# Ordering of the scalar engine's query one-hot construction in the attention edge phase

A Trainium2 kernel in raw Bass, reviewed for correctness before it was run.

## The reference

~~~python
import numpy as np
import jax
import jax.numpy as jnp
def _softmax(x, axis=-1):
    return jax.nn.softmax(x, axis=axis)
def _gelu(x):
    return jax.nn.gelu(x, approximate=True)
def _silu(x):
    return jax.nn.silu(x)
def _sigmoid(x):
    return jax.nn.sigmoid(x)
def _layernorm(x, axis=-1, eps=1e-05):
    m = jnp.mean(x, axis=axis, keepdims=True)
    v = jnp.var(x, axis=axis, keepdims=True)
    return (x - m) / jnp.sqrt(v + eps)
def _scatter_add(tgt, idx, src, axis=0):
    return tgt.at[idx].add(src)
def _segment_sum(src, seg, n):
    return jax.ops.segment_sum(src, seg, n)
kernel_name = 'mk_gnn_ffn_d2_gnn_r32_8d2dfb'
def setup_inputs(seed: int=0):
    np.random.seed(seed)
    _w = jnp.asarray
    def _rec_inputs():
        import jax
        import jax.numpy as jnp
        _gk = jax.random.key(seed)
        x = -0.0006008 + 1.001 * jax.random.normal(jax.random.fold_in(_gk, 1), (3125, 256), jnp.float32)
        src = jax.random.randint(jax.random.fold_in(_gk, 2), (50000,), 0, 3125, jnp.int32)
        dst = jnp.minimum((3125 * jax.random.uniform(jax.random.fold_in(_gk, 3), (50000,)) ** 2.0).astype(jnp.int32), 99999)
        _o = jnp.argsort(dst, stable=True)
        src = src[_o]
        dst = dst[_o]
        edge_attr_64 = 0.000151818 + 1.00006 * jax.random.normal(jax.random.fold_in(_gk, 12), (50000, 64), jnp.float32)
        edge_weight = jax.random.uniform(jax.random.fold_in(_gk, 14), (50000,), jnp.float32, 0.0, 0.999998)
        return (x, src, dst, edge_attr_64, edge_weight)
    x, src, dst, edge_attr_64, edge_weight = _rec_inputs()
    def _L0_gnn_setup():
        import jax, jax.numpy as jnp
        import numpy as np
        import math
        HIDDEN = 256
        NUM_GAUSSIANS = 64
        NUM_FILTERS = 256
        CUTOFF = 1.0
        COSINE_OFFSET = 0.0
        N_NODES = 10000
        N_EDGES = 10000
        def ssp(x):
            return jax.nn.softplus(x) - jnp.log(2.0).astype(x.dtype)
        key = jax.random.key(seed)
        ks = jax.random.split(key, 12)
        def xavier(k, fan_out, fan_in):
            a = math.sqrt(6.0 / (fan_in + fan_out))
            return jax.random.uniform(k, (fan_out, fan_in), jnp.float32, -a, a)
        x = jax.random.normal(ks[0], (N_NODES, HIDDEN), jnp.float32)
        ji_pairs = jax.random.randint(ks[1], (2, N_EDGES), 0, N_NODES, jnp.int64)
        e_ji = jax.random.uniform(ks[2], (N_EDGES,), jnp.float32)
        e_ji_basis = jax.random.normal(ks[3], (N_EDGES, NUM_GAUSSIANS), jnp.float32)
        return {'x': x, 'ji_pairs': ji_pairs, 'e_ji': e_ji, 'e_ji_basis': e_ji_basis, 'fw1': xavier(ks[4], NUM_FILTERS, NUM_GAUSSIANS), 'fb1': jnp.zeros((NUM_FILTERS,), jnp.float32), 'fw2': xavier(ks[5], NUM_FILTERS, NUM_FILTERS), 'fb2': jnp.zeros((NUM_FILTERS,), jnp.float32), 'w1': xavier(ks[6], NUM_FILTERS, HIDDEN), 'w2': xavier(ks[7], HIDDEN, NUM_FILTERS), 'b2': jnp.zeros((HIDDEN,), jnp.float32), 'w3': xavier(ks[8], HIDDEN, HIDDEN), 'b3': jnp.zeros((HIDDEN,), jnp.float32)}
    _L0_gnn_all = _L0_gnn_setup()
    _L0_gnn_in = {k: v for k, v in _L0_gnn_all.items() if k in ('fw1', 'fb1', 'fw2', 'fb2', 'w1', 'w2', 'b2', 'w3', 'b3')}
    del _L0_gnn_all
    def _L0_ffn_setup():
        import jax, jax.numpy as jnp
        import numpy as np
        NUM_EXPERTS = 8
        TOP_K = 2
        B, S, D = (8, 256, 256)
        def _moe(tokens, router_w, w1, b1, w2, b2):
            N = tokens.shape[0]
            E = router_w.shape[0]
            logits = tokens.astype(jnp.float32) @ router_w.astype(jnp.float32).T
            probs = jax.nn.softmax(logits, axis=-1)
            rw, re = jax.lax.top_k(probs, TOP_K)
            if TOP_K > 1:
                rw = rw / jnp.maximum(rw.sum(-1, keepdims=True), 1e-12)
            rw = rw.astype(tokens.dtype)
            combine = jnp.zeros((N, E), tokens.dtype).at[jnp.arange(N)[:, None], re].set(rw)
            out = tokens
            for e in range(E):
                h = jax.nn.gelu(tokens @ w1[e] + b1[e], approximate=False)
                y = h @ w2[e] + b2[e]
                out = out + combine[:, e:e + 1] * y
            return out
        key = jax.random.key(seed)
        ks = jax.random.split(key, 4)
        scale = 1.0 / np.sqrt(D).astype(np.float32)
        return {'input_embeddings': jax.random.normal(ks[0], (B, S, D), jnp.float32), 'router_w': jax.random.normal(ks[1], (NUM_EXPERTS, D), jnp.float32) * scale, 'w1': jax.random.normal(ks[2], (NUM_EXPERTS, D, D), jnp.float32) * scale, 'b1': jnp.zeros((NUM_EXPERTS, D), jnp.float32), 'w2': jax.random.normal(ks[3], (NUM_EXPERTS, D, D), jnp.float32) * scale, 'b2': jnp.zeros((NUM_EXPERTS, D), jnp.float32)}
    _L0_ffn_all = _L0_ffn_setup()
    _L0_ffn_in = {k: v for k, v in _L0_ffn_all.items() if k in ('router_w', 'w1', 'b1', 'w2', 'b2')}
    del _L0_ffn_all
    def _L1_gnn_setup():
        import jax, jax.numpy as jnp
        import numpy as np
        N = 50000
        E = 25000
        DIM = 256
        H = 8
        DH = DIM // H
        SCALE = DH ** (-0.5)
        key = jax.random.key(seed)
        ks = jax.random.split(key, 7)
        h = jax.random.normal(ks[0], (N, DIM), dtype=jnp.float32)
        src = jax.random.randint(ks[1], (E,), 0, N, dtype=jnp.int32)
        dst = jax.random.randint(ks[2], (E,), 0, N, dtype=jnp.int32)
        W_qkv = jax.random.normal(ks[3], (DIM, 3 * DIM), dtype=jnp.float32) * DIM ** (-0.5)
        b_qkv = jnp.zeros((3 * DIM,), dtype=jnp.float32)
        W_out = jax.random.normal(ks[4], (DIM, DIM), dtype=jnp.float32) * DIM ** (-0.5)
        b_out = jnp.zeros((DIM,), dtype=jnp.float32)
        return {'h': h, 'src': src, 'dst': dst, 'W_qkv': W_qkv, 'b_qkv': b_qkv, 'W_out': W_out, 'b_out': b_out}
    _L1_gnn_all = _L1_gnn_setup()
    _L1_gnn_in = {k: v for k, v in _L1_gnn_all.items() if k in ('W_qkv', 'b_qkv', 'W_out', 'b_out')}
    del _L1_gnn_all
    def _L1_ffn_setup():
        import jax, jax.numpy as jnp
        import numpy as np
        B, S, D = (8, 128, 256)
        H = 4 * D
        CAPACITY = 0.5
        key = jax.random.key(seed)
        ks = jax.random.split(key, 6)
        x = jax.random.normal(ks[0], (B, S, D), dtype=jnp.float32)
        attention_mask = jnp.zeros((B, 1, 1, S), dtype=jnp.float32)
        wr = jax.random.normal(ks[1], (D, 1), dtype=jnp.float32) * 0.02
        br = jnp.zeros((1,), dtype=jnp.float32)
        w1 = jax.random.normal(ks[2], (D, H), dtype=jnp.float32) * 0.02
        b1 = jnp.zeros((H,), dtype=jnp.float32)
        w2 = jax.random.normal(ks[3], (H, D), dtype=jnp.float32) * 0.02
        b2 = jnp.zeros((D,), dtype=jnp.float32)
        return {'x': x, 'attention_mask': attention_mask, 'wr': wr, 'br': br, 'w1': w1, 'b1': b1, 'w2': w2, 'b2': b2}
    _L1_ffn_all = _L1_ffn_setup()
    _L1_ffn_in = {k: v for k, v in _L1_ffn_all.items() if k in ('attention_mask', 'wr', 'br', 'w1', 'b1', 'w2', 'b2')}
    del _L1_ffn_all
    return {'x': x, 'src': src, 'dst': dst, 'edge_attr_64': edge_attr_64, 'edge_weight': edge_weight, 'L0_gnn_fw1': _L0_gnn_in['fw1'], 'L0_gnn_fb1': _L0_gnn_in['fb1'], 'L0_gnn_fw2': _L0_gnn_in['fw2'], 'L0_gnn_fb2': _L0_gnn_in['fb2'], 'L0_gnn_w1': _L0_gnn_in['w1'], 'L0_gnn_w2': _L0_gnn_in['w2'], 'L0_gnn_b2': _L0_gnn_in['b2'], 'L0_gnn_w3': _L0_gnn_in['w3'], 'L0_gnn_b3': _L0_gnn_in['b3'], 'L0_ffn_router_w': _L0_ffn_in['router_w'], 'L0_ffn_w1': _L0_ffn_in['w1'], 'L0_ffn_b1': _L0_ffn_in['b1'], 'L0_ffn_w2': _L0_ffn_in['w2'], 'L0_ffn_b2': _L0_ffn_in['b2'], 'L1_gnn_W_qkv': _L1_gnn_in['W_qkv'], 'L1_gnn_b_qkv': _L1_gnn_in['b_qkv'], 'L1_gnn_W_out': _L1_gnn_in['W_out'], 'L1_gnn_b_out': _L1_gnn_in['b_out'], 'L1_ffn_attention_mask': _L1_ffn_in['attention_mask'], 'L1_ffn_wr': _L1_ffn_in['wr'], 'L1_ffn_br': _L1_ffn_in['br'], 'L1_ffn_w1': _L1_ffn_in['w1'], 'L1_ffn_b1': _L1_ffn_in['b1'], 'L1_ffn_w2': _L1_ffn_in['w2'], 'L1_ffn_b2': _L1_ffn_in['b2']}
def reference(x, src, dst, edge_attr_64, edge_weight, L0_gnn_fw1, L0_gnn_fb1, L0_gnn_fw2, L0_gnn_fb2, L0_gnn_w1, L0_gnn_w2, L0_gnn_b2, L0_gnn_w3, L0_gnn_b3, L0_ffn_router_w, L0_ffn_w1, L0_ffn_b1, L0_ffn_w2, L0_ffn_b2, L1_gnn_W_qkv, L1_gnn_b_qkv, L1_gnn_W_out, L1_gnn_b_out, L1_ffn_attention_mask, L1_ffn_wr, L1_ffn_br, L1_ffn_w1, L1_ffn_b1, L1_ffn_w2, L1_ffn_b2):
    import jax
    import jax.numpy as jnp
    def _L0_gnn_ref(x, ji_pairs, e_ji, e_ji_basis, fw1, fb1, fw2, fb2, w1, w2, b2, w3, b3):
        import jax, jax.numpy as jnp
        import numpy as np
        import math
        HIDDEN = 256
        NUM_GAUSSIANS = 64
        NUM_FILTERS = 256
        CUTOFF = 1.0
        COSINE_OFFSET = 0.0
        N_NODES = 10000
        N_EDGES = 10000
        def ssp(x):
            return jax.nn.softplus(x) - jnp.log(2.0).astype(x.dtype)
        pi = jnp.asarray(math.pi, x.dtype)
        C = 0.25 * (jnp.cos((e_ji - COSINE_OFFSET) * pi / (CUTOFF - COSINE_OFFSET)) + 1.0)
        W = ssp(e_ji_basis @ fw1.T + fb1) @ fw2.T + fb2
        W = W * C[:, None]
        h = x @ w1.T
        src, dst = (ji_pairs[0], ji_pairs[1])
        msg = h[src] * W
        agg = jax.ops.segment_sum(msg, dst, num_segments=x.shape[0])
        out = agg @ w2.T + b2
        out = ssp(out) @ w3.T + b3
        return out
    def _L0_ffn_ref(input_embeddings, router_w, w1, b1, w2, b2):
        import jax, jax.numpy as jnp
        import numpy as np
        NUM_EXPERTS = 8
        TOP_K = 2
        B, S, D = (8, 256, 256)
        def _moe(tokens, router_w, w1, b1, w2, b2):
            N = tokens.shape[0]
            E = router_w.shape[0]
            logits = tokens.astype(jnp.float32) @ router_w.astype(jnp.float32).T
            probs = jax.nn.softmax(logits, axis=-1)
            rw, re = jax.lax.top_k(probs, TOP_K)
            if TOP_K > 1:
                rw = rw / jnp.maximum(rw.sum(-1, keepdims=True), 1e-12)
            rw = rw.astype(tokens.dtype)
            combine = jnp.zeros((N, E), tokens.dtype).at[jnp.arange(N)[:, None], re].set(rw)
            out = tokens
            for e in range(E):
                h = jax.nn.gelu(tokens @ w1[e] + b1[e], approximate=False)
                y = h @ w2[e] + b2[e]
                out = out + combine[:, e:e + 1] * y
            return out
        b, s, d = input_embeddings.shape
        tokens = input_embeddings.reshape(b * s, d)
        return _moe(tokens, router_w, w1, b1, w2, b2).reshape(b, s, d)
    def _L1_gnn_ref(h, src, dst, W_qkv, b_qkv, W_out, b_out):
        import jax, jax.numpy as jnp
        import numpy as np
        N = 50000
        E = 25000
        DIM = 256
        H = 8
        DH = DIM // H
        SCALE = DH ** (-0.5)
        n = h.shape[0]
        qkv = (h @ W_qkv + b_qkv).reshape(n, 3, H, DH)
        q, k, v = (qkv[:, 0], qkv[:, 1], qkv[:, 2])
        score = jnp.einsum('ehd,ehd->eh', q[dst], k[src]) * SCALE
        mx = jax.ops.segment_max(score, dst, num_segments=n)
        ex = jnp.exp(score - mx[dst])
        denom = jax.ops.segment_sum(ex, dst, num_segments=n)
        attn = ex / denom[dst]
        msg = attn[:, :, None] * v[src]
        h_new = jax.ops.segment_sum(msg, dst, num_segments=n)
        h_out = jnp.transpose(h_new, (0, 2, 1)).reshape(n, DIM)
        return (h_out + h) @ W_out + b_out
    def _L1_ffn_ref(x, attention_mask, wr, br, w1, b1, w2, b2):
        import jax, jax.numpy as jnp
        import numpy as np
        B, S, D = (8, 128, 256)
        H = 4 * D
        CAPACITY = 0.5
        b, s, d = x.shape
        weights = (jnp.einsum('bsd,do->bso', x, wr) + br)[..., 0]
        k = max(1, int(CAPACITY * s))
        kk = k - 1 if k > 1 else 1
        _, idx = jax.lax.top_k(weights, k)
        sel_idx = idx[:, :kk]
        sel = jnp.take_along_axis(x, sel_idx[:, :, None], axis=1)
        h = jax.nn.gelu(jnp.einsum('bkd,dh->bkh', sel, w1) + b1)
        y = jnp.einsum('bkh,hd->bkd', h, w2) + b2
        w_sel = jnp.take_along_axis(weights, sel_idx, axis=1)
        y = y * w_sel[..., None]
        batch_idx = jnp.arange(b)[:, None]
        processed = jnp.zeros_like(x).at[batch_idx, sel_idx].set(y)
        return processed + x
    edge_index = jnp.stack([src, dst])
    x = x + _L0_gnn_ref(_layernorm(x, axis=-1), edge_index, edge_weight, edge_attr_64, L0_gnn_fw1, L0_gnn_fb1, L0_gnn_fw2, L0_gnn_fb2, L0_gnn_w1, L0_gnn_w2, L0_gnn_b2, L0_gnn_w3, L0_gnn_b3)
    x = x + _L0_ffn_ref(_layernorm(x, axis=-1)[None], L0_ffn_router_w, L0_ffn_w1, L0_ffn_b1, L0_ffn_w2, L0_ffn_b2)[0]
    x = x + _L1_gnn_ref(_layernorm(x, axis=-1), src, dst, L1_gnn_W_qkv, L1_gnn_b_qkv, L1_gnn_W_out, L1_gnn_b_out)
    x = x + _L1_ffn_ref(_layernorm(x, axis=-1)[None], L1_ffn_attention_mask, L1_ffn_wr, L1_ffn_br, L1_ffn_w1, L1_ffn_b1, L1_ffn_w2, L1_ffn_b2)[0]
    return x
_drawn_inputs = setup_inputs
def setup_inputs(seed=0):
    import zlib
    import numpy as np
    out = dict(_drawn_inputs(seed))
    spreads = {'L0_gnn_fb1': (0.0, 0.1),
     'L0_gnn_fb2': (0.0, 0.1),
     'L0_gnn_b2': (0.0, 0.1),
     'L0_gnn_b3': (0.0, 0.1),
     'L0_ffn_b1': (0.0, 0.316),
     'L0_ffn_b2': (0.0, 0.1),
     'L1_gnn_b_qkv': (0.0, 0.1),
     'L1_gnn_b_out': (0.0, 0.1),
     'L1_ffn_b1': (0.0, 0.8),
     'L1_ffn_b2': (0.0, 0.8)}
    factors = {'L1_ffn_wr': 6.587, 'L1_ffn_w1': 8.0, 'L1_ffn_w2': 7.474}
    for name, (base, spread) in spreads.items():
        noise = np.random.default_rng([zlib.crc32(name.encode()), seed]).standard_normal(out[name].shape)
        drawn = base * np.exp(spread * noise) if base else spread * noise
        out[name] = jnp.asarray(drawn.astype(out[name].dtype))
    for name, factor in factors.items():
        out[name] = (out[name] * factor).astype(out[name].dtype)
    return out
~~~

## The kernel before

This version failed with a data race:

~~~text
RaceCondition: Single-core race (core 0)
WRITE(a_apart) without proper synchronization with prior op READ(a_apart) which is Activation instruction #1264, but this WRITE is only synchronized with Activation instructions through #1263.
Prior Instruction I-17694 : ACT Activation out=[dt.float32@x_set+5120:[[6400, 128], [1, 512]]] in=[dt.float32@a_apart_set:[[512, 128], [1, 512]], 1, -1, 0] func=ActivationFunctionType.Relu  update:S[a_spread]++1
Current Instruction I-17698 : ACT Activation out=[dt.float32@a_apart_set:[[512, 128], [1, 256]]] in=[dt.int32@a_to_set+512:[[1024, 128], [1, 256]], dt.float32@node_id_set+4:[[448, 128], [1, 1]], -1, 0] func=ActivationFunctionType.Abs  update:S[a_apart]++1
~~~

Parts that the change does not touch are left out, as marked.

~~~python
from contextlib import ExitStack
import numpy as np
import concourse.bass as bass
from concourse import mybir
F32 = mybir.dt.float32
F32R = mybir.dt.float32r
I32 = mybir.dt.int32
ALU = mybir.AluOpType
ACT = mybir.ActivationFunctionType
AX = mybir.AxisListType
P = 128
N, D, E = 3125, 256, 50000
KC = D // P
NW = -(-N // P)
NP = NW * P
GT = 5
NG = NW // GT
GN = GT * P
HALF = GN // 2
CT = 2
TE = CT * P
NT = -(-(E + 1) // TE)
EP = NT * TE
NI = NT + NW - 1
NC = NI * CT
RT, RC = 98, 2
GA = 64
IG = 4
JG = IG // CT
NIG = NC // IG
H, DH = 8, 32
SCALE = DH ** -0.5
CH = 16
CI = -(-NC // CH)
NCP = CI * CH
CE = CI * P
NCH = NCP // CH
BIG = 3.0e38
NEG = -1.0e30
LN2 = float(np.log(np.float32(2.0)))
EPS = 1e-5
NEXP = 8
TOPK = 2
HF = 4 * D
KEEP = N // 2 - 1
SP_CAP = 80.0
ROW = D + 2 * NEXP
TILE = 2 * P
REGION = NP + TILE
NTILE = (TOPK * NP + NEXP * (TILE - 1)) // TILE
assert JG == 2 and NW % GT == 0 and RT * RC == NT and NI % JG == 0 and RT <= P
class Core:
    def __init__(self, nc):
# ... lines 54 to 57 left out
    def sb(self, name, shape, dt=F32, scope=None):
        return (scope or self.keep).enter_context(self.nc.sbuf_tensor(name, shape, dt))
    def ps(self, name, shape, dt=F32, scope=None):
        return (scope or self.keep).enter_context(self.nc.psum_tensor(name, shape, dt))
    def sem(self, name):
        kind = name.rsplit("_", 1)[-1]
        if not kind.endswith("gate"):
            self.phase_sems.append(self.nc.alloc_semaphore(name=name))
            return self.phase_sems[-1]
        if kind not in self.gates:
            self.gates[kind] = self.keep.enter_context(self.nc.semaphore(kind))
# ... lines 69 to 87 left out
def prepare(c, A):
# ... lines 89 to 100 left out
    with ExitStack() as s:
# ... lines 102 to 126 left out
        with nc.Block() as block:
# ... lines 128 to 145 left out
            def _(dve):
# ... lines 147 to 159 left out
                v.tensor_copy(c.t_row[:, :], t_all[0:1, :]).then_inc(s_pick, 1)
                v.tensor_tensor(c.g_row[:, :], w_all[0:1, 0:NI:JG], w_all[0:1, 1:NI:JG], ALU.add).then_inc(s_pick, 1)
                for k in range(RC):
                    v.tensor_scalar(pick[:, k, :], t_all[0:RT, :], tcol[:, k:k + 1], None, ALU.is_equal).then_inc(s_pick, 1)
# ... lines 164 to 205 left out
class Group:
    COUNT, UNROLL = NIG, 8
# ... lines 208 to 212 left out
class Window:
    COUNT, UNROLL = NW, GT
# ... lines 215 to 246 left out
def item_values(eng, g, row, most):
    return [eng.value_load(row[0:1, bass.ds(g.n * JG + j, 1)], min_val=0, max_val=most) for j in range(JG)]
def item_windows(eng, c, n):
    both = eng.value_load(c.g_row[0:1, bass.ds(n, 1)], min_val=0, max_val=2 * (NW - 1))
# ... lines 251 to 284 left out
def source_features(c, A):
    nc = c.nc
    with ExitStack() as s:
# ... lines 288 to 300 left out
        s_w, s_t, s_xT, s_h, s_ho, s_st = (c.sem("n0_" + n) for n in ("weights", "transposed", "xT", "h", "hout", "stored"))
        s_xn, s_ag, s_dg = c.sem("n0_normed"), c.sem("n0_agate"), c.sem("n0_dgate")
        with nc.Block() as block:
            @block.sync
# ... lines 305 to 361 left out
            def _(act):
                def step(at):
                    t = at(1)
                    if real(t):
                        need(act, s_ag, (s_t, t.n + 1), (s_h, t.n - GT + 1))
                        nc.scalar.copy(xT[:, t.slot, :, :], tp[t.bank][:, 0:KC, :]).then_inc(s_xT, 1)
                    t = at(0)
                    if real(t):
                        need(act, s_ag, (s_h, t.n + 1))
                        nc.scalar.copy(window(ho, t.n), hp[t.bank][:, 0:D]).then_inc(s_ho, 1)
                rounds(act, step, 1, 0, Window)
def edges_first(c, A):
    nc = c.nc
    W2 = IG * P
    with ExitStack() as s:
# ... lines 377 to 396 left out
        s_rows = [c.sem(f"e1_rows{p}") for p in range(8)]
        s_idx, s_ag, s_pg, s_dg = c.sem("e1_idx"), c.sem("e1_agate"), c.sem("e1_pgate"), c.sem("e1_dgate")
        s_z, s_exp, s_ln, s_hid, s_hh, s_hl = (c.sem("e1_" + n) for n in ("z", "exp", "ln", "hid", "hidhigh", "hidlow"))
        s_w, s_msg, s_agg, s_acc = (c.sem("e1_" + n) for n in ("w", "msg", "agg", "acc"))
        with nc.Block() as block:
            @block.sync
            def _(sp):
                def load(at):
# ... lines 405 to 408 left out
                    need(sp, None, (s_z, g.n - 3), own=True)
                    for j in range(JG):
                        sp.dma_start(ea[0:GA, g.slot4, j * TE:(j + 1) * TE], A["eaT"][:, bass.ds(tiles[j] * TE, TE)]).then_inc(s_ea[g.slot4], 16)
                    if isinstance(g.n, int) and g.n == 1:
# ... lines 413 to 431 left out
            def _(pe):
# ... lines 433 to 435 left out
                def add_item(g, j, wins):
                    need(pe, None, (s_msg, g.n + 1), (s_acc, g.n * JG + j), own=True)
                    for half in range(CT):
                        t = j * CT + half
                        last = mm(bank(wins[j]), hot[:, g.slot4, t, :], msg[:, g.slot4, t, :], start=False, stop=False, skip_group_check=True)
                    last.then_inc(s_agg, 1)
                def step(at):
# ... lines 443 to 447 left out
                    if real(g):
                        need(pe, None, (s_ea[g.slot4], (g.turn4 + 1) * 16 * JG), (s_hid, g.n - 1), own=True)
                        for m in range(KC):
                            z, cols = zp[g.slot][:, m * W2:(m + 1) * W2], slice(m * P, (m + 1) * P)
# ... lines 452 to 470 left out
            def _(act):
# ... lines 472 to 476 left out
                def keep(a, j, wins):
                    need(act, s_ag, (s_agg, a.n * JG + j + 1))
                    nc.scalar.copy(flat(c.sums[:, bass.ds(wins[j], 1), 0:D]), bank(wins[j]))
                    nc.scalar.copy(other(wins[j]), zero[:, :]).then_inc(s_acc, 1)
                def step(at):
# ... lines 482 to 486 left out
                    if real(g):
                        need(act, s_ag, (s_hid, g.n + 1), (s_w, g.n - 3))
                        nc.scalar.copy(hidh[:, g.slot4, :], hid[:, g.slot, :]).then_inc(s_hh, 1)
                    if real(a):
                        keep(a, 1, wins)
                    g = at(4)
                    if real(g):
                        need(act, s_ag, (s_z, g.n + 1))
                        nc.scalar.activation(soft[:, g.slot, :], zp[g.slot][:, :], ACT.Exp).then_inc(s_exp, 1)
                        need(act, s_ag, (s_exp, g.n + 1))
                        nc.scalar.activation(soft[:, g.slot, :], soft[:, g.slot, :], ACT.Ln, bias=1.0).then_inc(s_ln, 1)
                    g = at(7)
# ... lines 499 to 502 left out
            def _(dve):
                v = nc.vector
                low = lambda to, x, h: v.tensor_tensor(to, x, h.bitcast(F32), ALU.subtract)
                def one_hot(g):
                    if real(g):
                        need(dve, s_dg, (s_agg, (g.n - 3) * JG))
                        for j in range(IG):
                            i = g.n * IG + j
                            v.scalar_tensor_tensor(hot[:, g.slot4, j, :], c.iota_n[:, :], c.dst_rel[:, bass.ds(i, 1)],
                                                   c.coef[:, bass.ds(i, 1)].broadcast_to([P, P]), ALU.is_equal, ALU.mult)
                def step(at):
# ... lines 514 to 522 left out
                    if real(g):
                        need(dve, s_dg, (s_w, g.n + 1), (s_agg, (g.n - 3) * JG), (s_rows[g.slot8], (g.turn8 + 1) * 64))
                        v.tensor_tensor(msg[:, g.slot4, :, :], wp[:, :].rearrange("p (a d) -> p a d", a=IG), rows[:, g.slot8, :, :], ALU.mult).then_inc(s_msg, 1)
                rounds(dve, step, 6, 1)
def nodes_first(c, A):
    nc = c.nc
    with ExitStack() as s:
        w2, w3, b2 = c.u_w2, c.u_w3, c.u_b2
        RU, SLOTS, LOADS = 3, 4, 3 * NEXP
        GROUPS, PLACES = [(0, 7), (7, 14), (14, 21), (21, 25)], [0, 7, 0, 7]
        GM, ROWS = 7, 14
# ... lines 534 to 581 left out
        stored = lambda g: sum(16 * TOPK * size(h) for h in range(g % 2, g + 1, 2))
        pairs = lambda g: -(-size(g) // 2)
        logits_of, ranks_of, totals_of = (lambda g, at=at: rp[:, at:at + size(g) * NEXP] for at in (0, 128, 256))
        def weight(n):
# ... lines 586 to 591 left out
        with nc.Block() as block:
# ... lines 593 to 638 left out
            def _(pe):
# ... lines 640 to 646 left out
                for r in steps:
                    for g in groups_at(r, lambda g: 5 + pairs(g)):
                        need(pe, None, (s_pk, g + 1), (s_cst, 11), own=True)
                        picked = sel[:, 0:size(g), :].rearrange("p j e -> p (j e)")
                        mm(ranks_of(g), before[:, :], picked, start=True, stop=True)
                        mm(totals_of(g), ones[:, :], picked, start=True, stop=True).then_inc(s_rk, 1)
                    for g in groups_at(r, lambda g: 3 + pairs(g)):
                        lo, hi = GROUPS[g]
                        need(pe, None, (s_kc, hi), (s_sh, g), (s_slot, g), own=True)
# ... lines 656 to 679 left out
                    for g, (lo, hi) in enumerate(GROUPS):
                        n = r - (hi + 1) - 3
                        if 0 <= n < pairs(g):
                            for t in range(lo + 2 * n, min(lo + 2 * n + 2, hi)):
                                need(pe, None, (s_tok, t + 1), (s_kc, lo + 2 * n), own=True)
                                transpose_window(nc, kp[:, (t - lo) % 2], row[:, at_row(t), 0:D], c.ident).then_inc(s_kt, 1)
            @block.scalar
            def _(act):
                act.preload_act_table_set("natural_log_exp_and_others")
                for r in steps:
# ... lines 690 to 695 left out
                    for g, (lo, hi) in enumerate(GROUPS):
                        n = r - (hi + 1) - 2
                        if 0 <= n < -(-size(g) // 3):
                            for t in range(lo + 3 * n, min(lo + 3 * n + 3, hi)):
                                need(act, s_agt, (s_var, 2 * g + 2), *([(s_mv[g % 2], stored(g - 2)), (s_res, GROUPS[g - 2][1])] if g >= 2 else []))
                                nc.scalar.activation(row[:, at_row(t), 0:D], window(c.x, t), ACT.Identity, bias=shifts[:, t:t + 1], scale=c.norm.rstd[:, t:t + 1]).then_inc(s_tok, 1)
                    for g in groups_at(r, lambda g: 4 + pairs(g)):
                        need(act, s_agt, (s_sh, g + 1))
                        nc.scalar.activation(lg[:, 0:size(g), :], lg[:, 0:size(g), :], ACT.Exp).then_inc(s_sm, 1)
# ... lines 705 to 719 left out
                    for g, (lo, hi) in enumerate(GROUPS):
                        n = r - (hi + 1) - 3
                        if 0 <= n < pairs(g):
                            end = min(lo + 2 * n + 2, hi)
                            for t in range(lo + 2 * n, end):
# ... lines 725 to 727 left out
            def _(dve):
# ... lines 729 to 802 left out
                for r in steps:
# ... lines 804 to 812 left out
                    if inside(t):
                        need(dve, s_dg, (s_x, t + 1))
                        v.bn_stats(c.norm.stat[:, t, :], c.x[:, t, :]).then_inc(s_st, 1)
                    for late, act_on in ((lambda g: 5 + pairs(g), place), (lambda g: 4 + pairs(g), route), (lambda g: 3 + pairs(g), shift), (lambda g: 1, roots), (lambda g: 0, variance)):
                        for g in groups_at(r, late):
                            act_on(g)
# ... lines 819 to 845 left out
class Tile:
    COUNT, UNROLL = NTILE, 6
    def __init__(self, it, q):
        self.n = it * 6 + q
        self.slot, self.turn = q % 6, it + q // 6
        self.slot3, self.turn3 = q % 3, it * 2 + q // 3
        self.pair = q % 2
def experts_sparse(c, A):
    nc = c.nc
    with ExitStack() as s:
# ... lines 856 to 863 left out
        names = ("const", "transposed", "high", "low", "h", "hid", "hidT", "hidhigh", "hidlow", "y", "gated", "to", "agate", "dgate", "pgate")
        s_cst, s_t, s_hi, s_lo, s_h, s_hid, s_gt, s_hh, s_hl, s_y, s_g, s_to, s_ag, s_dg, s_pg = (c.sem("m_" + n) for n in names)
        s_rows = [c.sem(f"m_rows{p}") for p in range(6)]
        s_out = [c.sem(f"m_out{p}") for p in range(3)]
# ... lines 868 to 871 left out
        with nc.Block() as block:
            @block.sync
            def _(sp):
                def step(at):
                    g = at(5)
                    if real(g):
                        start = sp.value_load(c.tile_row[0:1, bass.ds(g.n, 1)], min_val=0, max_val=NEXP * REGION)
                        need(sp, None, (s_g, g.n - 5), (s_to, g.n - 5), own=True)
                        sp.dma_start(rows[:, g.slot], c.slots[bass.ds(start, TILE), :].rearrange("(p h) d -> p h d", h=2)).then_inc(s_rows[g.slot], 16)
                rounds(sp, step, 5, 0, Tile)
            @block.gpsimd
            def _(pool):
                nc.gpsimd.memset(share[:, :].bitcast(F32), 1.0 / GA).then_inc(s_cst, 1)
                def step(at):
                    g = at(-1)
                    if real(g):
                        need(pool, s_pg, (s_g, g.n + 1), (s_to, g.n + 1))
                        for h in range(2):
                            nc.gpsimd.indirect_dma_start(out=c.y_dram, out_offset=bass.IndirectOffsetOnAxis(ap=to[:, g.slot3, h:h + 1], axis=0),
# ... lines 891 to 895 left out
            def _(pe):
                mm = nc.tensor.matmul
                def step(at):
# ... lines 899 to 901 left out
                    if real(g):
                        need(pe, None, (s_rows[g.slot], (g.turn + 1) * 16), (s_lo, g.n - 1), own=True)
                        for k in range(KC):
                            for h in range(2):
                                last = nc.tensor.transpose(tp[g.pair][:, k * TILE + h * P:k * TILE + (h + 1) * P], rows[:, g.slot, h, k * P:(k + 1) * P], c.ident[:, :])
                        last.then_inc(s_t, 1)
                    def layer(to, n, xh, xl, pair, e):
                        wh, wl = weight(c.m_wh, n, e), weight(c.m_wl, n, e)
                        b = c.m_bhl[:, n * NEXP:2 * NEXP][:, bass.ds(e, 1), :].rearrange("p a d -> p (a d)")
                        for h in range(2):
                            y, own = to[:, h * D:(h + 1) * D], slice(h * P, (h + 1) * P)
                            for k in range(KC):
                                mm(y, xl[:, pair, k, own], wh[:, k * D:(k + 1) * D], start=(k == 0), stop=False)
                                mm(y, xh[:, pair, k, own], wl[:, k * D:(k + 1) * D], start=False, stop=False)
                            mm(y, share[:, :], b, start=False, stop=False)
                            for k in range(KC):
                                last = mm(y, xh[:, pair, k, own], wh[:, k * D:(k + 1) * D], start=False, stop=(k == KC - 1))
                        return last
                    g = at(2)
                    if real(g):
                        need(pe, None, (s_lo, g.n + 1), (s_hid, g.n - 1), own=True)
                        layer(hp[g.pair], 0, xTh, xTl, g.pair, both >> 3).then_inc(s_h, 1)
                    g = at(1)
                    if real(g):
                        need(pe, None, (s_hid, g.n + 1), (s_hl, g.n - 1), own=True)
                        for k in range(KC):
                            for h in range(2):
                                last = nc.tensor.transpose(gp[g.pair][:, k * TILE + h * P:k * TILE + (h + 1) * P], hid[:, g.pair, h, k * P:(k + 1) * P], c.ident[:, :])
                        last.then_inc(s_gt, 1)
                    g = at(0)
                    if real(g):
                        need(pe, None, (s_hl, g.n + 1), (s_g, g.n - 1), own=True)
                        layer(yp[g.pair], 1, hidh, hidl, g.pair, both & (NEXP - 1)).then_inc(s_y, 1)
                pe.wait_ge(s_cst, 1)
                rounds(pe, step, 3, 0, Tile)
            @block.scalar
            def _(act):
                a = nc.scalar
                def step(at):
# ... lines 941 to 943 left out
                    if real(g):
                        need(act, s_ag, (s_t, g.n + 1), (s_h, g.n - 1))
                        a.copy(xTh[:, g.pair, :, :], halves(tp[g.pair])).then_inc(s_hi, 1)
                    g = at(2)
                    if real(g):
                        need(act, s_ag, (s_h, g.n + 1), (s_gt, g.n - 1))
                        a.activation(hid[:, g.pair, :, :], halves(hp[g.pair]), ACT.Gelu).then_inc(s_hid, 1)
                    g = at(1)
                    if real(g):
                        need(act, s_ag, (s_gt, g.n + 1), (s_y, g.n - 1))
                        a.copy(hidh[:, g.pair, :, :], halves(gp[g.pair])).then_inc(s_hh, 1)
                    g = at(0)
                    if real(g):
                        need(act, s_ag, (s_out[g.slot3], g.turn3 * 32), (s_rows[g.slot], (g.turn + 1) * 16))
                        a.copy(to[:, g.slot3, :], rows[:, g.slot, :, bass.ds(e + (D + NEXP), 1)].rearrange("p h a -> p (h a)")).then_inc(s_to, 1)
                rounds(act, step, 3, 0, Tile)
            @block.vector
            def _(dve):
                v = nc.vector
                low = lambda to, x, h: v.tensor_tensor(to, x, h.bitcast(F32), ALU.subtract)
                def step(at):
                    g = at(3)
                    if real(g):
                        need(dve, s_dg, (s_hi, g.n + 1), (s_h, g.n - 1))
                        low(xTl[:, g.pair, :, :], halves(tp[g.pair]), xTh[:, g.pair, :, :]).then_inc(s_lo, 1)
                    g = at(-1)
                    if real(g):
                        e = expert_of(dve, g.n)
                        need(dve, s_dg, (s_y, g.n + 1), (s_out[g.slot3], g.turn3 * 32), (s_rows[g.slot], (g.turn + 1) * 16))
                        for h in range(2):
                            last = v.tensor_scalar(ys[:, g.slot3, h, :], yp[g.pair][:, h * D:(h + 1) * D], rows[:, g.slot, h, bass.ds(e + D, 1)], None, ALU.mult)
                        last.then_inc(s_g, 1)
                    g = at(1)
                    if real(g):
                        need(dve, s_dg, (s_hh, g.n + 1), (s_y, g.n - 1))
                        low(hidl[:, g.pair, :, :], halves(gp[g.pair]), hidh[:, g.pair, :, :]).then_inc(s_hl, 1)
                rounds(dve, step, 3, 1, Tile)
def experts(c, A, routed):
    nc = c.nc
    name = "m_" if routed else "f_"
    NB = NEXP if routed else HF // D
# ... lines 985 to 987 left out
    SLOTS = 4
    with ExitStack() as s:
# ... lines 990 to 1004 left out
        sems = lambda *ns: (c.sem(name + n) for n in ns)
        s_ld, s_cst, s_wt, s_t, s_xc, s_xT, s_h, s_hid, s_lo, s_y, s_acc, s_dg, s_ag = sems(
            "loaded", "const", "weights", "transposed", "nextT", "xT", "h", "hid", "hidlow", "y", "acc", "dgate", "agate")
        s_b2, s_hi, s_res, s_tok = sems("biases", "xThigh", "residual", "tok")
# ... lines 1009 to 1019 left out
        ROUTING = 14
# ... lines 1021 to 1027 left out
        with nc.Block() as block:
# ... lines 1029 to 1136 left out
            def _(act):
                a = nc.scalar
                def copies(n, windows):
                    need(act, s_ag, (s_t, n * GT + windows[-1] + 1), (s_xT, n), *([(s_lg, n)] if routed else []))
                    for j in windows:
                        a.copy(nextT[:, :].rearrange("p (k n) -> p k n", k=KC)[:, :, j * P:(j + 1) * P], tp[:, j - windows[0], :, :]).then_inc(s_xc, 1)
                def exponentials(n):
                    need(act, s_ag, (s_sub, n + 1))
                    a.activation(lg[:, :, :], lg[:, :, :], ACT.Exp).then_inc(s_exp, 1)
                def group(g):
                    for e in range(NB):
                        if e in turns and not final(g):
                            copies(g + 1, turns[e])
                        step = g * NB + e
                        need(act, s_ag, (s_h, step + 1), (s_lo, step - 1), (s_y, step - 1))
                        for to in (hid, hidh):
                            for m in range(KC):
# ... lines 1154 to 1271 left out
def project_qkv(c, A):
    nc = c.nc
    RING, LATE = 5, 5
    GROUPS = [(0, 1), (1, 3), (3, 5)] + [(t, t + GT) for t in range(GT, NW, GT)]
    closing = {hi - 1: n for n, (lo, hi) in enumerate(GROUPS)}
    group_of = [n for n, (lo, hi) in enumerate(GROUPS) for _ in range(lo, hi)]
    with ExitStack() as s:
# ... lines 1279 to 1286 left out
        qp = [c.ps(f"q_p{n}", [P, 1024], F32, s) for n in range(2)]
        names = ("normed", "loaded", "weights", "transposed", "high", "low", "rows", "sum", "dgate", "agate", "pgate", "pair", "x", "stats", "inv", "rstd", "chain", "cleared")
        s_xn, s_ld, s_w, s_t, s_hi, s_lo, s_r, s_s, s_dg, s_ag, s_pg, s_pr, s_x, s_st, s_inv, s_rs, s_c, s_clr = (c.sem("q_" + n) for n in names)
        s_kv = [c.sem(f"q_kv{n}") for n in range(GT)]
        s_ab = [c.sem(f"q_ab{n}") for n in range(RING)]
# ... lines 1292 to 1294 left out
        with nc.Block() as block:
# ... lines 1296 to 1348 left out
            def _(act):
# ... lines 1350 to 1353 left out
                for r in range(-8, NW):
                    n = closing.get(r + 7)
                    if n is not None:
                        lo, hi = GROUPS[n]
                        need(act, s_ag, (s_inv, n + 1))
                        nc.scalar.activation(c.norm.rstd[:, lo:hi], c.norm.var[:, lo:hi], ACT.Sqrt).then_inc(s_rs, 1)
                    t = r + 2
                    if inside(t):
                        need(act, s_ag, (s_t, t + 1), (s_r, t - GT + 1))
                        nc.scalar.copy(xTh[:, t % GT, :, :], by_chunk(tp[t % 2])).then_inc(s_hi, 1)
            @block.vector
# ... lines 1365 to 1399 left out
def segments(c, A):
    nc = c.nc
    LAST = P - 1
    with ExitStack() as s:
# ... lines 1404 to 1414 left out
        UP, DOWN, WRAP_UP, WRAP_DOWN = range(4)
        BASE = {UP: H, DOWN: -H, WRAP_UP: H - P, WRAP_DOWN: P - H}
# ... lines 1417 to 1487 left out
class Edges:
    COUNT, UNROLL, RING, CHUNK = NIG, 20, 10, CH // IG
    def __init__(self, it, q):
        self.n = it * self.UNROLL + q
        self.slot, self.turn = q % self.RING, it * (self.UNROLL // self.RING) + q // self.RING
        self.pair, self.pairs = q % 2, it * (self.UNROLL // 2) + q // 2
        self.place = q % self.CHUNK
        self.chunk = it * (self.UNROLL // self.CHUNK) + q // self.CHUNK
# ... lines 1496 to 1498 left out
def attention_edges(c, A):
    nc = c.nc
    R, DM, ROW, LAG = Edges.RING, D + H, 2 * D + H, 6
    CHAIN = 7
    with ExitStack() as s:
# ... lines 1504 to 1520 left out
        qp = [c.ps(f"a_q{p}", [P, IG * D], F32, s) for p in range(2)]
        ap = [c.ps(f"a_agg{p}", [P, 512], F32, s) for p in range(JG)]
        misc = c.ps("a_misc", [P, 512], F32, s)
        scT, tails, carries, grow, exs = misc[:, 0:P], misc[0:H, 128:128 + 2 * CH], misc[:, 160:196], misc[:, 196:196 + H], misc[:, 256:256 + P]
        s_rows = [c.sem(f"a_rows{p}") for p in range(R)]
        s_to = [c.sem(f"a_to{p}") for p in range(2)]
        names = ("idx", "hot", "spread", "q", "prod", "score", "msg", "agg", "acc", "dgate", "agate", "apart")
        s_idx, s_hot, s_sp, s_q, s_pr, s_sc, s_msg, s_agg, s_acc, s_dg, s_ag, s_ap = (c.sem("a_" + n) for n in names)
        names = ("scT", "chain", "ends", "tails", "scans", "carries", "diff", "fall", "exp", "factor", "first", "grow", "exT", "ex", "rescaled", "next", "new")
        s_sT, s_v, s_en, s_tl, s_cs, s_ca, s_df, s_fl, s_exp, s_f, s_fi, s_gr, s_xT, s_ex, s_rs, s_next, s_new = (c.sem("a_" + n) for n in names)
        four = lambda g: slice(g.slot * IG, (g.slot + 1) * IG)
        with nc.Block() as block:
            @block.sync
            def _(sp):
                sp.dma_start(c.o_w[:, :, :], A["W_out"].rearrange("(k p) n -> p k n", p=P)).then_inc(s_next, 16)
                sp.dma_start(c.o_b[:, :], bcast_rows(A["b_out"], P)).then_inc(s_next, 16)
                def load(at):
                    g = at(4)
                    if real(g):
                        tiles = item_values(sp, g, c.t_row, NT - 1)
                        need(sp, None, (s_sp, g.n - 1), own=True)
                        for j in range(JG):
                            sp.dma_start(to[:, g.pair, j * TE:(j + 1) * TE], A["dst_row"][0:1, bass.ds(tiles[j] * TE, TE)].broadcast_to([P, TE])).then_inc(s_to[g.pair], 16)
                rounds(sp, load, 4, 0, Edges)
                sp.wait_ge(s_next, 32)
            @block.gpsimd
            def _(pool):
                def step(at):
                    g = at(3)
                    if real(g):
                        need(pool, c.sem("poolgate"), (s_idx, g.n + 1), (s_agg, (g.n - R + 1) * JG))
                        for j in range(IG):
                            nc.gpsimd.indirect_dma_start(out=rows[:, g.slot * IG + j, 0:2 * D], out_offset=None, in_=c.kv_dram,
                                                         in_offset=bass.IndirectOffsetOnAxis(ap=idx[:, g.slot, j:j + 1], axis=0)).then_inc(s_rows[g.slot], 16)
                rounds(pool, step, 4, LAG + 1, Edges)
            @block.scalar
            def _(act):
                act.preload_act_table_set("natural_log_exp_and_others")
                def step(at):
                    g = at(4)
                    if real(g):
                        need(act, s_ag, (s_rows[g.slot], g.turn * 64))
                        nc.scalar.copy(idx[:, g.slot, :], c.src_i[:, bass.ds(g.n * IG, IG)]).then_inc(s_idx, 1)
                    i = at(0)
                    if i.place == 1 and closed(i.chunk - 1):
                        ch = i.chunk - 1
                        need(act, s_ag, (s_df, ch + 1), (s_xT, ch))
                        nc.scalar.activation(exT[:, :], diff[:, :], ACT.Exp, scale=SCALE).then_inc(s_exp, 1)
                        need(act, s_ag, (s_fl, ch + 1), (s_fi, 2 * ch))
                        nc.scalar.activation(factor[:, :], fall[:, :], ACT.Exp, scale=SCALE).then_inc(s_f, 1)
                        need(act, s_ag, (s_xT, ch + 1))
                        t = 0
                        while t < CH // IG:
                            at_slot = at(t - 1 - CH // IG)
                            k = 1
                            while t + k < CH // IG and at_slot.slot + k < R:
                                k += 1
                            if real(at_slot):
                                k = min(k, NIG - at_slot.n) if isinstance(at_slot.n, int) else k
                                last = nc.scalar.copy(rows[:, at_slot.slot * IG:(at_slot.slot + k) * IG, 2 * D:ROW],
                                                      exs[:, t * IG * H:(t + k) * IG * H].rearrange("p (t h) -> p t h", h=H))
                            t += k
                        last.then_inc(s_ex, 1)
                    if i.place == 2 and closed(i.chunk):
                        need(act, s_ag, (s_df, i.chunk), (s_cs, 2 * i.chunk))
                        nc.scalar.copy(new[:, :], c.new[:, bass.ds(i.chunk, 1), :].rearrange("p a n -> p (a n)")).then_inc(s_new, 1)
                        nc.scalar.copy(passes[:, :, :], c.passes[:, :, bass.ds(i.chunk, 1), :].rearrange("p w a t -> p w (a t)")).then_inc(s_new, 1)
                    h = at(2)
                    if real(h):
                        need(act, s_ag, (s_to[h.pair], h.pairs * 16 * JG + 16 * JG), (s_q, h.n - 1))
                        for j in range(JG):
                            nc.scalar.activation(apart[:, j * TE:(j + 1) * TE], to[:, h.pair, j * TE:(j + 1) * TE], ACT.Abs,
                                                 bias=c.node_id[:, bass.ds(h.n * IG + j * CT, 1)], scale=-1.0).then_inc(s_ap, 1)
                        need(act, s_ag, (s_ap, (h.n + 1) * JG))
                        nc.scalar.activation(spread[:, h.pair, :, :].rearrange("p a n -> p (a n)"), apart[:, :], ACT.Relu, bias=1.0, scale=-1.0).then_inc(s_sp, 1)
                rounds(act, step, 4, LAG + 1, Edges)
            @block.tensor
            def _(pe):
                mm, tr = nc.tensor.matmul, nc.tensor.transpose
                def step(at):
                    i = at(0)
                    ch = i.chunk - 1
                    if i.place == 0 and closed(ch):
                        need(pe, None, (s_sc, min(i.n, NIG) if isinstance(i.n, int) else i.n), (s_rs, 2 * ch), own=True)
                        tr(scT, sc[:, at(-1).cslot, :, :].rearrange("p t h -> p (t h)"), c.ident[:, :]).then_inc(s_sT, 1)
                    if i.place == 1 and closed(ch):
                        need(pe, None, (s_cs, 2 * ch + 2), own=True)
                        mm(carries[:, 0:2 * (CH + 1)], c.heads_of_row[:, :], c.carried[:, :, :].rearrange("p a t -> p (a t)"), start=True, stop=True).then_inc(s_ca, 1)
                    g = at(1)
                    if real(g):
                        wins = item_windows(pe, c, g.n)
                        need(pe, None, (s_sp, g.n + 1), (s_pr, g.n - 1), own=True)
                        for j in range(IG):
                            last = mm(qp[g.pair][:, j * D:(j + 1) * D], spread[:, g.pair, j, :], window(c.q, wins[j // CT]), start=True, stop=True)
                        last.then_inc(s_q, 1)
                    m = at(-LAG)
                    if real(m):
                        for j in range(JG):
                            need(pe, None, (s_msg, m.n + 1), (s_hot, m.n + 1), (s_acc, (m.n - 1) * JG + j + 1), own=True)
                            for half in range(CT):
                                t = m.slot * IG + j * CT + half
                                last = mm(ap[j][:, 0:DM], hot[:, t, :], rows[:, t, D:ROW], start=(half == 0), stop=(half == CT - 1))
                            last.then_inc(s_agg, 1)
                    if i.place == 0 and closed(ch):
                        need(pe, None, (s_en, ch + 1), own=True)
                        mm(tails, c.rows_of_head[:, :], ends[:, :, :].rearrange("p a t -> p (a t)"), start=True, stop=True).then_inc(s_tl, 1)
                    if i.place == 1 and closed(ch):
                        need(pe, None, (s_exp, ch + 1), own=True)
                        tr(exs, exT[:, :], c.ident[:, :]).then_inc(s_xT, 1)
                    if i.place == 1 and closed(ch):
                        need(pe, None, (s_fi, 2 * ch + 2), (s_ex, ch + 1), own=True)
                        mm(grow, first[:, :], diag[:, :], start=True, stop=True).then_inc(s_gr, 1)
                rounds(pe, step, 4, LAG + 1, Edges)
            @block.vector
            def _(dve):
                v = nc.vector
                by_head = lambda t: t.rearrange("p t (h d) -> p t h d", h=H)
                flat = lambda t: t.rearrange("p a n -> p (a n)")
                back = lambda t: t[:, ::-1]
                own = c.own_tile[:, :].rearrange("p (a t) -> p a t", a=1).broadcast_to([P, 2, CH])
                def linked(ch, n):
                    count = [n]
                    def link(ins):
                        count[0] += 1
                        ins.then_inc(s_v, 1)
                        need(dve, s_dg, (s_v, ch * CHAIN + count[0]))
                    return link
                def step(at):
# ... lines 1649 to 1651 left out
                    if real(a):
                        wins = item_windows(dve, c, a.n)
                        for j in range(JG):
                            need(dve, s_dg, (s_agg, a.n * JG + j + 1), (s_acc, a.n * JG + j), *([(s_rs, 2 * a.chunk + 2)] if a.place == 0 else []))
                            to = window(c.sums, wins[j])
                            v.tensor_tensor(to, to, ap[j][:, 0:DM], ALU.add).then_inc(s_acc, 1)
# ... lines 1658 to 1662 left out
                    if i.place == 2 and closed(ch):
                        w, _ = item_windows(dve, c, ch * (CH // IG))
                        need(dve, s_dg, (s_gr, ch + 1), (s_acc, (i.n - LAG) * JG))
                        to = c.agg[:, bass.ds(w, 1), 0:D].rearrange("p a (h d) -> p (a h) d", h=H)
                        v.scalar_tensor_tensor(to, grow.rearrange("p (h a) -> p h a", a=1).broadcast_to([P, H, DH]), 1.0, to, ALU.add, ALU.mult).then_inc(s_rs, 1)
                        to = flat(c.agg[:, bass.ds(w, 1), D:DM])
                        v.scalar_tensor_tensor(to, grow, 1.0, to, ALU.add, ALU.mult).then_inc(s_rs, 1)
                    if real(i):
                        need(dve, s_dg, (s_q, i.n + 1), (s_rows[i.slot], (i.turn + 1) * 64))
                        keys = rows[:, four(i), 0:D]
                        v.tensor_tensor(keys, qp[i.pair][:, :].rearrange("p (a d) -> p a d", a=IG), keys, ALU.mult).then_inc(s_pr, 1)
                    if i.place == 0 and closed(ch):
                        link = linked(ch, 0)
# ... lines 1676 to 1694 left out
                    if real(h):
                        need(dve, s_dg, (s_agg, (h.n - R + 1) * JG))
                        rel = c.dst_rel[:, bass.ds(h.n * IG, IG)].rearrange("p (t a) -> p t a", a=1).broadcast_to([P, IG, P])
                        v.tensor_tensor(hot[:, four(h), :], c.iota_n[:, :].rearrange("p (a n) -> p a n", a=1).broadcast_to([P, IG, P]), rel, ALU.is_equal).then_inc(s_hot, 1)
# ... lines 1699 to 1709 left out
def attention_out(c, A):
    nc = c.nc
    c.norm.begin("n3")
    with ExitStack() as s:
# ... lines 1714 to 1720 left out
        names = ("chain", "scaled", "hc", "transposed", "xT", "rows", "added", "x", "dgate", "agate", "pgate", "tok")
        s_d, s_sc, s_hc, s_t, s_xT, s_r, s_add, s_x, s_dg, s_ag, s_pg, s_tok = (c.sem("o_" + n) for n in names)
        s_back = [c.sem(f"o_back{n}") for n in range(NG)]
        with nc.Block() as block:
# ... lines 1725 to 1753 left out
            def _(act):
                def step(at):
                    t = at(1)
                    if real(t):
                        need(act, s_ag, (s_t, t.n + 1), (s_r, t.n - GT + 1))
                        nc.scalar.copy(xT[:, t.slot, :, :], tp[t.bank][:, 0:D].rearrange("p (k n) -> p k n", k=KC)).then_inc(s_xT, 1)
                rounds(act, step, 1, 0, Window)
# ... lines 1761 to 1791 left out
def select_tokens(c, A):
    nc = c.nc
    DIGITS = [25, 18, 11, 4, 0]
    WIDTH = [7, 7, 7, 7, 4]
    SIGN = -2 ** 31
# ... lines 1797 to 1900 left out
def build_program(nc, A, out, upto=99):
# ... lines 1902 to 1907 left out
    with c.keep:
        c.out = out
        c.h_dram = nc.dram_tensor("h_table", (NP, D), F32, kind="Internal").ap()
        c.kv_dram = nc.dram_tensor("kv_table", (NP, 2 * D), F32, kind="Internal").ap()
        c.slots = nc.dram_tensor("expert_rows", (NEXP * REGION + TILE, ROW), F32, kind="Internal").ap()
        c.y_dram = nc.dram_tensor("expert_out", (TOPK * NP, D), F32, kind="Internal").ap()
        c.x_dram = nc.dram_tensor("x_table", (NP, D), F32, kind="Internal").ap()
# ... lines 1915 to 1961 left out
def layouts(inputs):
    f = lambda n: np.ascontiguousarray(np.asarray(inputs[n]))
    pad_e = lambda a, v: np.concatenate([a, np.full((EP - E,) + a.shape[1:], v, a.dtype)])
    A = {}
# ... lines 1966 to 1994 left out
def kernel(**inputs):
# ... lines 1996 to 1999 left out
    A = {k[3:]: nc.dram_tensor(k, v.shape, mybir.dt.from_np(v.dtype), kind="ExternalInput").ap() for k, v in arrays.items()}
    out = nc.dram_tensor("out", (NP, D), F32, kind="ExternalOutput").ap()
# ... lines 2002 to 2005 left out
~~~

## The change

In the attention edge phase the scalar engine builds a one-hot matrix that spreads each window's queries onto its edges. It computes the distance |node id − destination| into `apart` with Abs, then `relu(1 − apart)` into `spread`, which the tensor engine uses as the stationary operand. `apart` is a single buffer that every group of edges overwrites. The change makes the Abs of a group wait until the Relu of the previous group has finished reading `apart`.

~~~diff
--- before.py
+++ after.py
@@ -1586,9 +1586,9 @@
                         nc.scalar.copy(new[:, :], c.new[:, bass.ds(i.chunk, 1), :].rearrange("p a n -> p (a n)")).then_inc(s_new, 1)
                         nc.scalar.copy(passes[:, :, :], c.passes[:, :, bass.ds(i.chunk, 1), :].rearrange("p w a t -> p w (a t)")).then_inc(s_new, 1)
                     h = at(2)
                     if real(h):
-                        need(act, s_ag, (s_to[h.pair], h.pairs * 16 * JG + 16 * JG), (s_q, h.n - 1))
+                        need(act, s_ag, (s_to[h.pair], h.pairs * 16 * JG + 16 * JG), (s_q, h.n - 1), (s_sp, h.n))
                         for j in range(JG):
                             nc.scalar.activation(apart[:, j * TE:(j + 1) * TE], to[:, h.pair, j * TE:(j + 1) * TE], ACT.Abs,
                                                  bias=c.node_id[:, bass.ds(h.n * IG + j * CT, 1)], scale=-1.0).then_inc(s_ap, 1)
                         need(act, s_ag, (s_ap, (h.n + 1) * JG))
~~~

## The check

The check is the build for the chip, then a run in the instruction-level simulator with its race detector on. The run must end, and the outputs must be finite and agree with the reference within bounds. The ways it can end:

A. it passes
B. a data race: two accesses to the same memory (SBUF, PSUM or DRAM) that nothing orders, a PSUM bank conflict among them
C. a semaphore race: a wait that different increments can meet, or an increment or clear that is not ordered with a wait and can change what the wait sees
D. deadlock or hang: instructions wait on each other for ever, whether the build finds the cycle, the simulator stops, or the run times out
E. NaN or inf turns up in an output or on the way
F. wrong values: finite, but they differ from the reference by more than the check allows
G. a read of memory that was never written or still holds another tile's data, or an access out of bounds
H. the build refuses the kernel: no space, an operand or instruction that the hardware rules do not allow, or a check of the builder such as low-precision accumulation
I. the chip stops the program with an error

## The review, before the run

**`apart` (least trusted, since it just failed).** ACT writes it with two Abs instructions per group and reads it with one Relu.
- The reported pair is the Relu of group 0 and the first Abs of group 1: `node_id_set+4` is column `h.n * IG` with `h.n = 1`.
- `s_sp` gains 1 per group, only on the Relu. Before the Abs of group n the count can reach n, from Relus 0 to n−1.
- The new wait `(s_sp, h.n)` therefore asks for exactly the Relu of group n−1. Group 0 asks for 0, which holds. Group 1 asks for 1, the missing edge.
- Read after write is ordered by `(s_ap, (h.n + 1) * JG)`: 2, 4, …, 220.
- Write after write follows, because the earlier Relu waited for both earlier Abs.

**Deadlock from the new wait.** The awaited Relu stands earlier in ACT's own program, so the wait cannot close a cycle by itself. The surrounding chain at round r:
- ACT builds group r+2 and needs `s_q >= r+1`, which PE reaches in round r−1.
- PE's queries for r+1 need `s_sp >= r+2`, given by ACT in round r−1.
- The `to` load for group g needs `s_sp >= g−1`, two groups behind.
- At place 1 ACT raises `s_exp` before it waits for `s_xT >= ch+1`, so PE can answer.

**Loop form.** NIG is 110 with UNROLL 20. `h.n` is an integer in peeled rounds and an affine expression of the trip inside the loop. Other waits already take such values, and a three-wait `need` with loop values already exists on DVE in `edges_first`. `need` and `rounds` are not shown, which leaves a small doubt.

**`to`.** DMA writes, Abs reads. Each pair gets 32 counts per group, and the wait is `h.pairs * 32 + 32`, with `pairs = it * 10 + q // 2`. Reuse two groups later waits for `s_sp >= g.n − 1`, the Relu of g−2, which itself waited for the Abs. No later load on that pair can be in flight during the wait.

**`spread`.** There are two slots. The Relu of group n overwrites what PE read for n−2, and `s_q >= n−1` covers that. PE waits for `s_sp >= n+1`. The report shows it in `x_set` at 5120; two slots of 512 end at 6144, inside the row of 6400.

**`idx` and `rows`.** `s_rows >= turn * 64` counts four gathers of 16 and frees `idx`. The gathers wait for `s_agg` of the group ten back. ACT's exponent copy goes to columns 2D:ROW, which the gathers do not touch. Its order after PE's old reads follows from gather, DVE product, score, transpose and `s_df`.

**`exT`, `factor`, `new`, `passes`.** Each ACT write names its reader's semaphore: `s_xT >= ch`, `s_fi >= 2*ch`, `s_cs >= 2*chunk`, `s_df >= chunk`. The DVE lines that read them are partly hidden.

**PSUM.** `qp` takes four banks, `ap` two and `misc` one. PE rewrites `qp` after `s_pr` and `ap[j]` after `s_acc`. The `misc` bank is shared by five uses; the visible PE writes wait for `s_rs`, `s_cs`, `s_exp` and `s_ex`. The change does not touch these, but the earlier run stopped at group 1, before any chunk closed in this phase. That is the main place for a second race.

**Numerics.** Ids up to about 3200 are exact in fp32, so Abs and Relu give exact 0 or 1. The Trainium skill's "ScalarE: Activation LUTs" page lists relu and abs as filler in every table set, so the preloaded set serves them beside Exp.

**Build.** The earlier version was built with the same shapes; only one more wait is added, on an existing semaphore.

Chances: A 74%, B 12%, C 2%, D 4%, E 1%, F 4%, G 1%, H 1%, I 1%.

Forecast: A.

## The result

The version passed the check. It also gave the right result on a Trainium2 chip.

## Why

**The reported place.** The earlier run decides it. The race detector named the Relu that reads `a_apart` as the prior instruction and an Abs that writes `a_apart` as the current one. The Abs takes its bias at `node_id_set+4`. With `h.n * IG + j * CT` and IG = 4, that is the first Abs of group 1, so the Relu before it belongs to group 0.

**Why the old wait was one group short.** Besides the data wait on `s_to`, the Abs waited for `(s_q, h.n - 1)`. That count means the tensor engine has done the queries of groups 0 to n−2. Each of those waited for `(s_sp, g.n + 1)`, so the Relu of n−2 is ordered by way of the tensor engine.

This suits `spread`, which has two slots chosen by `h.pair`. `apart` has one copy, so it needs the Relu of n−1. For group 1 the old wait was `s_q >= 0`, which holds from the start.

**Why the new wait fits.** `s_sp` rises by 1 on each Relu and nowhere else in the visible code. `(s_sp, h.n)` before group n therefore means that Relus 0 to n−1 have finished. Group 0 asks for 0, group 1 for 1, and the last of the 110 groups for 109. The wait stands before the `for j in range(JG)` loop, so it guards both halves of `apart`.

The other direction was already ordered: `need(act, s_ag, (s_ap, (h.n + 1) * JG))` makes the Relu wait for both Abs writes of its group. Together the two waits put both Abs of a group before its Relu, and that Relu before the next group's Abs; the two Abs of one group write separate halves and need no order between them.

**Why it does not hang.** The Relu of n−1 stands earlier in the scalar engine's own code than the Abs of n that waits for it. It needs nothing that comes after that Abs on the same engine. The wait can cost overlap but adds no edge that points forward.

**Slips close by (not run).**
- `(s_sp, h.n - 1)` would order only the Relu of n−2, which `s_q` already gave, and the reported race would remain.
- `(s_sp, h.n + 1)` would hang. The Abs of n, earlier in code, would wait for the Relu of n, which stands behind it on the same engine.
- The wait placed only after the Abs loop would protect nothing, since the writes would already have been issued.

**Neighbouring buffers.** `to` is loaded again for group g only after `(s_sp, g.n - 1)`, that is after the Relu of g−2, which itself waited for the Abs reads of that slot. `spread` is written for group n only after the queries of n−2.

**The rest of the phase.** The earlier run stopped at group 1, before any chunk of four groups had closed in this phase. The softmax chain, the shared `misc` bank and the rescaling had therefore not been exercised here by that run. The passing run covers them, with the race detector on.

**Not settled.** The bodies of `need` and `rounds` are among the lines left out, so how three waits are issued is not shown; the pass shows only that they held here. Nothing shows whether the old version would have given wrong numbers on a chip. The Trainium skill's "VectorE: DVE Perf Modes" page reports stale same-engine reads after writes without a semaphore, but this was a write after a read.

## On a chip

A simulator pass leaves open the real timing between engines, and the Trainium skill's "PSUM — Partial Sum Buffer" page says the hardware neither arbitrates nor stalls when two engines meet in one bank and quadrant. The result reports a right answer on a Trainium2 chip, which closes the question for the run made there; it rests on that statement, since no chip log is shown.

## The review in hindsight

The forecast was right. The deciding step was the count: "The new wait `(s_sp, h.n)` therefore asks for exactly the Relu of group n−1." It came from reading the group numbers out of the race report and from noting that only the Relu raises `s_sp`. The second deciding step was that the awaited Relu "stands earlier in ACT's own program", which closes the hang.

Two small gaps remain. The review did not say why the old `(s_q, h.n - 1)` fell short: it orders the queries and the Relu of n−2, which covers the two slots of `spread` but not the single `apart`. That would have explained the fault as well as the repair.

Its lists of waits were also incomplete. The deadlock chain leaves out that the query matmul waits for `(s_pr, g.n - 1)` too, though the PSUM paragraph names `s_pr`. The `tails` write into `misc` waits for `(s_en, ch + 1)`, which is not mentioned. Neither gap changed the outcome.

Its reserve of 12% on a second race was reasonable, because the earlier run had stopped before any chunk closed in this phase.

## What to carry to other kernels

When one wait guards several buffers, work out for each how many groups back it reaches and compare that with the number of copies. A wait that reaches two groups back can cover the reuse of two slots but falls one short for a single buffer. Count this between instructions of one engine as well, since the race detector here did not accept program order as ordering. When adding a wait on the engine's own semaphore, check that the increment it needs stands earlier in that engine's code.
